# A change to a kernel

A Trainium2 kernel in raw Bass for eight cores. Each change is traced through the code before it is run; then its result is given, and at the end why.

## The inputs

From the reference program:

~~~python
kernel_name = 'mk_sandwich_d1_jaxref_2048_5f0d7f'
def setup_inputs(seed: int = 0):
    np.random.seed(seed)
    _w = jnp.asarray
    def _L0_attn_setup():
        import jax, jax.numpy as jnp
        import numpy as np
        import math
        D = 256
        N = 2048
        B = 8
        N_PLUS_1 = 2048
        key = jax.random.key(seed)
        k1, k2, k3, k4, k5 = jax.random.split(key, 5)
        scale = 1.0 / math.sqrt(D)
        return {'Z_in': jax.random.normal(k1, (B, D + 1, N), dtype=jnp.float32), 'A_l': jax.random.normal(k2, (D, D), dtype=jnp.float32) * scale, 'r_l': jax.random.normal(k3, (1,), dtype=jnp.float32), 'B_l': jax.random.normal(k4, (D, D), dtype=jnp.float32) * scale, 'C_l': jax.random.normal(k5, (D, D), dtype=jnp.float32) * scale}
    _L0_attn_in = _L0_attn_setup()
    def _L0_ffn_setup():
        import jax, jax.numpy as jnp
        import numpy as np
        HIDDEN = 2048
        INTER = 5632
        B, S = (2, 2048)
        def _ternary(key, shape):
            return jax.random.randint(key, shape, -1, 2).astype(jnp.float32)
        key = jax.random.key(seed)
        ks = jax.random.split(key, 7)
        x = jax.random.normal(ks[0], (B, S, HIDDEN), dtype=jnp.float32)
        gate_w = _ternary(ks[1], (INTER, HIDDEN))
        up_w = _ternary(ks[2], (INTER, HIDDEN))
        down_w = _ternary(ks[3], (HIDDEN, INTER))
        gate_s = jax.random.uniform(ks[4], (INTER,), minval=0.01, maxval=0.1, dtype=jnp.float32)
        up_s = jax.random.uniform(ks[5], (INTER,), minval=0.01, maxval=0.1, dtype=jnp.float32)
        down_s = jax.random.uniform(ks[6], (HIDDEN,), minval=0.01, maxval=0.1, dtype=jnp.float32)
        return {'x': x, 'gate_w': gate_w, 'up_w': up_w, 'down_w': down_w, 'gate_s': gate_s, 'up_s': up_s, 'down_s': down_s}
    _L0_ffn_in = _L0_ffn_setup()
    _d = {
        "L0_attn_Z_in": _L0_attn_in["Z_in"],
        "L0_attn_A_l": _L0_attn_in["A_l"],
        "L0_attn_r_l": _L0_attn_in["r_l"],
        "L0_attn_B_l": _L0_attn_in["B_l"],
        "L0_attn_C_l": _L0_attn_in["C_l"],
        "L0_ffn_gate_w": _L0_ffn_in["gate_w"],
        "L0_ffn_up_w": _L0_ffn_in["up_w"],
        "L0_ffn_down_w": _L0_ffn_in["down_w"],
        "L0_ffn_gate_s": _L0_ffn_in["gate_s"],
        "L0_ffn_up_s": _L0_ffn_in["up_s"],
        "L0_ffn_down_s": _L0_ffn_in["down_s"],
    }
    _x0 = _d["L0_attn_Z_in"]
    _d["L0_attn_Z_in"] = jax.random.normal(jax.random.fold_in(jax.random.key(seed), 1), (4, 2048, 2048), dtype=_x0.dtype)
    del _x0
    return _d
~~~

## The kernel

This version passes the check below. Parts that the changes do not touch are left out, as marked.

~~~python
from contextlib import ExitStack
import numpy as np
import ml_dtypes
import concourse.bass as bass
import concourse.mybir as mybir
from concourse.bass_utils import run_bass_kernel_spmd
F32 = mybir.dt.float32
BF16 = mybir.dt.bfloat16
AF = mybir.ActivationFunctionType
ALU = mybir.AluOpType
AX = mybir.AxisListType
P = 128
D = 2048
R = 1024
DT = R // P
NT = D // P
MQ = 512
NQ = D // MQ
J = 256
II = 5632
IT = II // P
# ... lines 22 to 36 stand in the diff
        5: (S1, T1), 6: (S2, T2), 7: (S3, T3)}
C_RL, C_MK, C_OM, C_LM, C_GS, C_US = 0, 1, 9, 17, 18, 62
C_N = 106
def build_nc():
    nc = bass.Bass("TRN2", target_bir_lowering=False,
                   dynamic_dma_scratch_size=4096)
    t_x = nc.dram_tensor("x", [R, D], F32, kind="ExternalInput")
    t_xtop = nc.dram_tensor("xtop", [J, D], F32, kind="ExternalInput")
    t_bc = nc.dram_tensor("bc", [P, 3, 2, J], F32, kind="ExternalInput")
# ... lines 46 to 54 stand in the diff
        return stack.enter_context(nc.sbuf_tensor(name, shape, dtype))
    cpk = sb("cpks", [P, C_N])
# ... lines 57 to 94 left out
    def views(size, *groups):
        out = []
        for group in groups:
            with ExitStack() as s:
# ... lines 99 to 128 stand in the diff
        return ps[:, b, :].bitcast(BF16)
    T0B, TRB, LNB = (0, 1, 2, 3), (4, 5), (6, 7)
    def sem(name):
        return es.enter_context(nc.semaphore(name))
    d_xt = [[sem(f"d_xt{jt}{k}") for k in range(2)] for jt in range(2)]
    d_bc, d_idm, d_cpk, d_amx = sem("d_bc"), sem("d_idm"), sem("d_cpk"), sem("d_amx")
# ... lines 135 to 141 stand in the diff
    p_g, p_v, p_s, p_xt, p_m, p_l = (sem(n) for n in (
        "p_g", "p_v", "p_s", "p_xt", "p_m", "p_l"))
    p_pl, p_p, p_d = sem("p_pl"), sem("p_p"), sem("p_d")
    v_eps, v_idle, v_own, v_mv, v_nb, v_xn, v_v, v_att = (sem(n) for n in (
        "v_eps", "v_idle", "v_own", "v_mv", "v_nb", "v_xn", "v_v", "v_att"))
    v_xt, v_st, v_nmu, v_ss, v_epi, v_va, v_x1, v_vb, v_ng, v_l = (
        sem(n) for n in ("v_xt", "v_st", "v_nmu", "v_ss", "v_epi", "v_va",
# ... lines 149 to 154 stand in the diff
        sem(n) for n in ("a_g", "a_own", "a_rx", "a_xn", "a_v", "a_att",
                         "a_xt", "a_amx", "a_cast", "a_sd"))
# ... lines 157 to 162 stand in the diff
                   if 8 * q + p <= n)
        if n % 8 in ATT_A[n // 8]:
# ... lines 165 to 175 left out
    def pn(m, k):
        if k in (1, 2):
            if m == 2:
                return k
            return 2 + 7 * (m - 3) + {1: 4, 2: 6}[k]
        if m == NM - 1:
            return 2 + 7 * (m - 2) + {6: 1, 5: 2, 7: 3, 4: 4, 3: 5}[k]
        return 2 + 7 * (m - 2) + {6: 1, 5: 2, 7: 3, 4: 5, 3: 7}[k]
# ... lines 184 to 191 left out
    def hn(gi, h):
        if gi < 2:
            return 1 + gi + 2 * h
        return 4 * (gi // 2) + {(0, 0): 1, (1, 1): 2, (1, 0): 3,
                                (0, 1): 4}[(gi % 2, h)]
# ... lines 197 to 203 stand in the diff
    LI_H = {2: (0, 0), 7: (1, 1), 4: (1, 0), 3: (0, 1)}
    LAST = DT - 1
# ... lines 206 to 219 stand in the diff
            e.dma_start(xr[:, i % 4, :],
                        t_x.ap()[dt * P:(dt + 1) * P, :]).then_inc(
                            d_xl[i % 4], 16)
        def store_x1(i):
            dt = ORD[i]
            e.wait_ge(v_x1, i + 1)
            e.dma_start(t_y.ap()[dt * P:(dt + 1) * P, :],
                        xr[:, i % 4, :]).then_inc(d_sp[i], 16)
        for k, (lo, hi) in enumerate([(0, R), (R, D)]):
            for jt in range(2):
                e.dma_start(xr[:, 2 + jt, lo:hi],
                            t_xtop.ap()[jt * P:(jt + 1) * P, lo:hi]).then_inc(
# ... lines 232 to 237 left out
        e.dma_start(stg[:, 2, :, :], t_bc.ap()[:, 2]).then_inc(d_amx, 16)
# ... lines 239 to 242 left out
        for p in range(DT):
            store_x1(p)
            if p < 4:
                e.wait_ge(d_sp[p], 16)
                e.wait_ge(a_lnf, p + 1)
                load_x(p + 4)
        e.wait_ge(p_p, pn(NM - 3, 3))
        e.dma_start(dsB[:, :], t_ds.ap()).then_inc(d_ds, 16)
# ... lines 251 to 325 stand in the diff
            for _ in range(n):
                e.matmul(ps[:, 3, :], att[:, NT - 1, 0:P],
                         att[:, NT - 1, 0:MQ], start=True, stop=True)
# ... lines 329 to 349 left out
        def score_mm(q, nt):
            n = 8 * q + nt // 2
            bk = pair_bank(n) + nt % 2
# ... lines 353 to 396 left out
        def xt_tr(i, g):
# ... lines 398 to 417 left out
            for k in range(8):
                nt = g * 8 + k
                if dt >= 2:
                    bk = ((2, 3) if i == 0 else TRB)[g]
# ... lines 422 to 432 left out
        def ltr(i):
            for g in range(2):
                if g == 0:
                    e.wait_ge(a_lnf, i + 1)
# ... lines 437 to 448 left out
        def plain(m, gi, h, bk):
            for ht in range(HT):
                t = e.matmul(
                    ps[:, bk, :],
                    wr[:, m, gi * 2 + ht // 8, (ht % 8) * P:(ht % 8 + 1) * P],
                    bop[:, (B11, B21, B12, B22)[2 * h + ht // 8], ht % 8, :],
                    start=(ht == 0), stop=(ht == HT - 1))
            t.then_inc(p_pl, 1)
# ... lines 457 to 463 stand in the diff
                    e.wait_ge(a_xt, 8)
                elif m == 3:
                    e.wait_ge(v_l, 8)
                else:
                    e.wait_ge(v_j, jn(m - 2, 3))
            elif k == 2:
                if m == 2:
                    e.wait_ge(v_xt, 8)
                else:
                    e.wait_ge(v_j, jn(m - 1, 2))
            elif k == 6:
                e.wait_ge(v_ws, wn(m, 2))
                e.wait_ge(a_c, cn(m, 1))
                if m == 2:
                    e.wait_ge(v_ts, 11)
            elif k == 5:
                if m == 2:
                    e.wait_ge(a_l, 8)
                elif (m - 1) % 2:
                    e.wait_ge(v_h, hn(m - 1, 0))
# ... lines 484 to 490 stand in the diff
            elif k == 4:
                e.wait_ge(a_c, cn(m, 7))
                if m == 2:
# ... lines 494 to 525 stand in the diff
        e.wait_ge(d_bc, 16)
        for kt in range(2):
            for it in range(2):
                t = e.matmul(ps[:, LNB[kt], 0:J],
                             bcb[:, 1, it, kt * P:(kt + 1) * P],
# ... lines 531 to 542 left out
        def spread(i, q, lo, nt):
            if nt < lo:
                return
            at = -(-(nt - lo) * NT // (NT - lo))
# ... lines 547 to 603 left out
        e.wait_ge(a_s, 1)
        plain(0, 0, 1, 0)
        e.wait_ge(v_h, 1)
        plain(0, 1, 1, 1)
        e.wait_ge(a_s, 2)
        plain(1, 0, 1, 2)
# ... lines 610 to 641 stand in the diff
                bk = 4 * (tt % 2) + hc
                if tt == 1:
                    e.wait_ge(*((v_j, jn(NM - 2, 3)), (v_j, jn(NM - 1, 2)),
# ... lines 645 to 657 stand in the diff
        def mine(ins):
# ... lines 659 to 662 left out
        def chunk(i, c):
# ... lines 664 to 667 left out
            e.bn_stats(bn6[:, c, :],
                       xr[:, i % 4, c * MQ:(c + 1) * MQ]).then_inc(v_st, 1)
        def ends(i):
# ... lines 671 to 680 left out
            if dt < 2:
# ... lines 682 to 688 left out
                e.scalar_tensor_tensor(
                    sS[:, dt:dt + 1], cpk[:, C_MK + dt:C_MK + dt + 1], rl,
                    sS[:, dt:dt + 1], ALU.mult, ALU.add).then_inc(v_ss, 1)
            else:
                if i == 0:
                    e.wait_ge(d_cpk, 16)
                e.tensor_tensor(
                    sS[:, dt:dt + 1], cpk[:, C_MK + dt:C_MK + dt + 1], rl,
                    ALU.mult).then_inc(v_ss, 1)
        def v_out(q, banks):
            e.wait_ge(p_v, 2 * q + 2)
            e.tensor_copy(V[:, 1, q * MQ:(q + 1) * MQ],
                          ps[:, banks[1], :]).then_inc(v_v, 1)
        def att_out(n):
# ... lines 703 to 705 left out
            bk = pair_bank(n)
            e.wait_ge(p_s, n + 1)
            e.tensor_scalar_max(
                att[:, 2 * p:2 * p + 2, q * MQ:(q + 1) * MQ],
                ps[:, bk:bk + 2, :], 0.0).then_inc(v_att, 1)
            if n == 31:
                e.wait_ge(v_att, att_by(n)[1] - 1)
                e.tensor_scalar(att[:, NT - 1, D - 1:D], att[:, NT - 1, D - 1:D],
                                cpk[:, C_LM:C_LM + 1], None,
                                ALU.mult).then_inc(v_att, 1)
        def xt_out(i):
            e.wait_ge(p_xt, 2 * i + 2)
            if ORD[i] >= 2:
                src = bank16(3 if i == 0 else TRB[1])
            else:
                src = ps[:, 6:8, :].rearrange("p b c -> p (b c)")
            e.tensor_copy(xT[:, i % 3, 8:16, :],
                          src.rearrange("p (k c) -> p k c", c=P)).then_inc(
                              v_xt, 1)
        def epi(i, q):
# ... lines 726 to 728 left out
            if q == 0:
# ... lines 730 to 732 left out
                if i > 1:
                    e.wait_ge(v_x1, i - 1)
# ... lines 735 to 747 left out
        def norm_a_var(i):
# ... lines 749 to 753 left out
            e.scalar_tensor_tensor(
                va[:, c], q1s[:, c], 1.0 / D, va[:, c],
                ALU.mult, ALU.add).then_inc(v_va, 1)
        def x1(i):
# ... lines 758 to 760 left out
            e.scalar_tensor_tensor(
                xr[:, i % 4, :], vp[:, i % 2, :], rN[:, c], xr[:, i % 4, :],
                ALU.mult, ALU.add, accum_out=s2a[:, c]).then_inc(v_x1, 1)
        def norm_b(i):
            dt = ORD[i]
            c = slice(dt, dt + 1)
            e.wait_ge(v_x1, i + 1)
# ... lines 768 to 774 left out
            e.scalar_tensor_tensor(
                vb[:, c], q2a[:, c], 1.0 / D, vb[:, c],
                ALU.mult, ALU.add).then_inc(v_vb, 1)
            e.wait_ge(a_r2, i + 1)
            e.scalar_tensor_tensor(
                ng2[:, c], s2a[:, c], -1.0 / D, r2[:, c],
                ALU.mult, ALU.mult).then_inc(v_ng, 1)
# ... lines 782 to 789 left out
        def t_sums(i):
# ... lines 791 to 793 left out
            for k, (out, in0, in1) in enumerate(
                    ((T1, B12, B11), (T2, B22, T1), (T4, B21, T2))):
                if k:
                    e.wait_ge(v_ts, 3 * (i - 4) + k)
                e.tensor_tensor(
                    bop[:, out, :, o:o + P], bop[:, in0, :, o:o + P],
# ... lines 800 to 824 stand in the diff
            bk = 5 if k == 2 else b_bk
            e.wait_ge(p_p, pn(m, 5 if k == 7 else k))
            e.wait_ge(a_c, cn(m, {2: 1, 7: 7, 3: 6}[k]))
            e.tensor_tensor(tmp[:, slot, :], tmp[:, slot, :], ps[:, bk, :],
                            ALU.add).then_inc(v_j, 1)
            if m % 2:
# ... lines 831 to 845 stand in the diff
            for jt in range(2):
                e.wait_ge(d_xt[jt][k], 16)
                for c in (2 * k, 2 * k + 1):
                    mine(e.bn_stats(bnx[:, jt, c, :],
                                    xr[:, 2 + jt, c * MQ:(c + 1) * MQ]))
# ... lines 851 to 857 left out
        e.scalar_tensor_tensor(nbx[:, :], mvx[:, 1, 0:1], -1.0, rx[:, 1:2],
                               ALU.mult, ALU.mult).then_inc(v_nb, 1)
        for q in range(NQ):
            qs = slice(q * MQ, (q + 1) * MQ)
            e.tensor_scalar(Xn[:, 0, qs], xr[:, 2, qs], mvx[:, 0, 0:1],
                            rx[:, 0:1], ALU.subtract, ALU.mult).then_inc(
# ... lines 864 to 963 left out
        for gi in range(2):
            e.wait_ge(p_pl, 2 + 2 * gi)
            gated(gi, 0, 2 + gi, ps[:, 1 + 2 * gi, :])
# ... lines 967 to 973 stand in the diff
            gated(gi, 1, 2 + gi, ps[:, 2 + gi, :])
# ... lines 975 to 1014 stand in the diff
            mine(e.tensor_scalar_mul(nmW[:, c], wsum[:, c], -1.0 / D))
            mine(e.scalar_tensor_tensor(
                vw[:, c], wsum[:, c], -1.0 / (D * D), wsum[:, c],
                ALU.mult, ALU.mult))
# ... lines 1019 to 1023 left out
        def variance(tt):
            c = slice(tt, tt + 1)
            settle()
            e.scalar_tensor_tensor(
                vw[:, c], wsq[:, c], 1.0 / D, vw[:, c],
                ALU.mult, ALU.add).then_inc(v_vw, 1)
        def bias(tt):
            c = slice(tt, tt + 1)
            e.wait_ge(a_rw, tt + 1)
            e.scalar_tensor_tensor(
                bW[:, c], nmW[:, c], rW[:, c], cN[:, c],
# ... lines 1035 to 1047 stand in the diff
        for tt in range(1, LAST):
            part(tt, 0)
# ... lines 1050 to 1065 left out
        sum_x1(6, 0, R).then_inc(v_st6, 1)
# ... lines 1067 to 1070 left out
        sum_x1(6, R, D).then_inc(v_st6, 1)
        bias(LAST)
        for k in range(4):
# ... lines 1074 to 1076 left out
            sum_x1(7, k * MQ, (k + 1) * MQ).then_inc(v_st7, 1)
    def scalar(e):
# ... lines 1079 to 1084 left out
        def v_out(q, banks):
            e.wait_ge(p_v, 2 * q + 1)
            e.copy(V[:, 0, q * MQ:(q + 1) * MQ],
                   ps[:, banks[0], :]).then_inc(a_v, 1)
        def att_out(n):
# ... lines 1090 to 1092 left out
            bk = pair_bank(n)
            e.wait_ge(p_s, n + 1)
            e.activation(att[:, 2 * p:2 * p + 2, q * MQ:(q + 1) * MQ],
                         ps[:, bk:bk + 2, :], AF.Relu).then_inc(a_att, 1)
# ... lines 1097 to 1113 left out
        def xt_out(i):
            e.wait_ge(p_xt, 2 * i + 1)
            if ORD[i] >= 2:
                src = bank16(2 if i == 0 else TRB[0])
            else:
                src = ps[:, 4:6, :].rearrange("p b c -> p (b c)")
            e.copy(xT[:, i % 3, 0:8, :],
                   src.rearrange("p (k c) -> p k c", c=P)).then_inc(a_xt, 1)
# ... lines 1122 to 1137 left out
        def square2(i):
            c = slice(ORD[i], ORD[i] + 1)
            e.wait_ge(v_x1, i + 1)
# ... lines 1141 to 1160 left out
        def silu(gi, h, q, src):
# ... lines 1162 to 1169 left out
            e.activation(sg[:, q, :], src, AF.Silu,
                         scale=cpk[:, C_GS + gi:C_GS + gi + 1]).then_inc(a_s, 1)
        def take(m, k):
            c = cn(m, k) - 1
            bk = banks_of(m)[0]
            e.wait_ge(p_p, pn(m, k))
            if c >= 4:
                m0, k0 = 2 + (c - 4) // 3, (2, 3, 7)[(c - 4) % 3]
                li, h = LI_H[k0]
                gi = 2 * (m0 // 2) + li
                e.wait_ge(*((v_h, hn(gi, h)) if m0 % 2 else (a_s, sn(gi, h))))
            e.copy(tmp[:, c % 4, :], ps[:, bk, :]).then_inc(a_c, 1)
        def joined(m, k):
            if m % 2 == 0:
                li, h = LI_H[k]
# ... lines 1185 to 1189 left out
        for kt in range(2):
            e.wait_ge(p_g, kt + 1)
            e.copy(gT[:, kt, :], ps[:, LNB[kt], 0:J]).then_inc(a_g, 1)
# ... lines 1193 to 1207 left out
        for p in range(8):
# ... lines 1209 to 1215 left out
            elif p == 6:
                e.wait_ge(d_amx, 16)
                e.copy(amixb[:, :, :], stg[:, 2, :, :]).then_inc(a_amx, 1)
# ... lines 1219 to 1266 left out
        for gi in range(2):
            e.wait_ge(p_pl, 1 + 2 * gi)
# ... lines 1269 to 1271 left out
        joined(2, 2)
        for gi in range(2):
# ... lines 1274 to 1279 stand in the diff
            if m + 1 < NM:
                take(m + 1, 1)
                if m % 2 == 0:
                    e.wait_ge(p_p, pn(m, 4))
# ... lines 1284 to 1296 stand in the diff
            e.wait_ge(v_vw, tt + 1)
            mine(e.activation(lnW[:, c], vw[:, c], AF.Ln, bias=eps_c[:, :]))
            settle()
            e.activation(rW[:, c], lnW[:, c], AF.Exp,
                         scale=-0.5).then_inc(a_rw, 1)
        def normed(tt, k):
# ... lines 1303 to 1309 stand in the diff
            rstd(tt - 1)
            normed(tt - 1, None)
# ... lines 1312 to 1331 left out
def kernel(L0_attn_Z_in, L0_attn_A_l, L0_attn_r_l, L0_attn_B_l, L0_attn_C_l,
# ... lines 1333 to 1335 left out
    Z = np.asarray(L0_attn_Z_in, dtype=f32)
# ... lines 1337 to 1342 left out
    down_w = np.asarray(L0_ffn_down_w, dtype=f32)
# ... lines 1344 to 1346 left out
    def pack_w(w):
        return w.T.reshape(HT, P, IT, P).transpose(2, 1, 0, 3).reshape(
            IT, P, D)
    def two(m):
        return m.reshape(2, P, J).transpose(1, 0, 2)
    gu = np.stack([pack_w(gate_w), pack_w(up_w)])
# ... lines 1353 to 1359 stand in the diff
    in_maps = []
    for c in range(8):
        b, h = c // 2, c % 2
        xr = np.ascontiguousarray(Z[b, h * R:(h + 1) * R, :])
# ... lines 1364 to 1389 left out
~~~

## The check

Each version is built for the chip and then run in the instruction-level simulator with its race detector on. The run must end, and the outputs must be finite and agree with the reference within bounds. A version can fail by a data race, a semaphore race, a deadlock, NaN or inf, wrong values, a read of memory that it has not written, or a refusal by the build. The simulator fills memory that was never written with NaN and refuses most reads of bytes that still belong to an earlier tile.

## Change 1, to the kernel above

~~~diff
--- before.py
+++ after.py
@@ -22,15 +22,15 @@
 HT = D // P
 EPS = 1e-5
 ORD = [2, 3, 0, 1, 4, 5, 6, 7]
-BLKS = [4] * 9 + [8]
+BLKS = [6] * 6 + [8]
 BASE = [sum(BLKS[:b]) for b in range(len(BLKS))]
 NB = len(BLKS)
 WS = 3
-HS = 8
-DS = 6
+HS = 10
 NM = IT
 A11, A12, A21, A22, S1, S2, S4 = range(7)
 S3 = A21
+Q11, Q12, Q22 = range(3)
 B11, B21, B12, B22, T1, T2, T4 = range(7)
 T3 = B12
 PROD = {1: (A11, B11), 2: (A12, B21), 3: (S4, B22), 4: (A22, T4),
@@ -46,9 +46,10 @@
     t_cpk = nc.dram_tensor("cpk", [P, C_N], F32, kind="ExternalInput")
     t_idm = nc.dram_tensor("idm", [P, 2, P], BF16, kind="ExternalInput")
     t_gu = nc.dram_tensor("gu", [NM, P, 4, R], F32, kind="ExternalInput")
-    t_dw = nc.dram_tensor("dw", [II, D], F32, kind="ExternalInput")
+    t_dw = nc.dram_tensor("dw", [2, IT, P, 2, MQ], F32, kind="ExternalInput")
     t_ds = nc.dram_tensor("dsr", [P, D], F32, kind="ExternalInput")
     t_y = nc.dram_tensor("y", [R, D], F32, kind="ExternalOutput")
+    t_c21 = nc.dram_tensor("c21", [4, P, R], F32, kind="Internal")
     es = ExitStack()
     glob = ExitStack()
     def sb(name, shape, dtype=F32, stack=glob):
@@ -99,30 +100,37 @@
                 out.append([sb(n, sh, dt, s) for n, sh, dt in group])
         sb(f"hold{nc.sbuf_base}", [P, size // 4])
         return out
-    ((vp, lc, pc), (stg,), (hdn, tmp, sg)) = views(
+    ((vp, lc, pc), (stg,), (hdn, tmp)) = views(
         28672,
         [("vp", [P, 2, D], F32), ("lc", [P, 2, D], BF16),
          ("pc", [P, D], BF16)],
         [("stg", [P, 3, 2, J], F32)],
-        [("hdn", [P, HS, R], BF16), ("tmp", [P, 4, MQ], F32),
-         ("sg", [P, 4, MQ], BF16)])
-    ((att,), (acc,)) = views(
-        65536, [("att", [P, NT, D], BF16)], [("acc", [P, DT, D], F32)])
-    ((bop,), (_, bcb, amixb, gT, Xn, V), (x1r, junk)) = views(
-        57344,
-        [("bop", [P, 7, 8, MQ], BF16)],
+        [("hdn", [P, HS, R], BF16), ("tmp", [P, 4, MQ], F32)])
+    ((_, bcb, amixb, gT, Xn, V, _, att),
+     (bop, _, acch, stage, dT),
+     (x1r, junk, _, accl), (_, dwm)) = views(
+        122880,
         [("padA", [P, 32768 // 4], F32),
          ("bcb", [P, 2, 2, J], BF16), ("amixb", [P, 2, J], BF16),
          ("gT", [P, 2, J], BF16),
-         ("Xn", [P, 2, D], BF16), ("V", [P, 2, D], BF16)],
-        [("x1r", [P, 2, D], F32), ("junk", [P, D], BF16)])
-    ((_, xT, xr), (wr, dwb), (dwx1, _, dsB, dwx0)) = views(
-        67584,
-        [("padB", [P, 22528 // 4], F32), ("xT", [P, 3, NT, P], BF16),
+         ("Xn", [P, 2, D], BF16), ("V", [P, 2, D], BF16),
+         ("padD", [P, 4096 // 4], F32), ("att", [P, NT, D], BF16)],
+        [("bop", [P, 7, 8, MQ], BF16), ("padH", [P, 4, R], F32),
+         ("acch", [P, 4, D], F32), ("stage", [P, 2, MQ], F32),
+         ("dT", [P, 3, 3, MQ], BF16)],
+        [("x1r", [P, 2, D], F32), ("junk", [P, D], BF16),
+         ("padE", [P, 20480 // 4], F32), ("accl", [P, 2, 4, R], F32)],
+        [("padG", [P, 110592 // 4], F32), ("dwm", [P, 2, 2, 2, MQ], BF16)])
+    ((_, xT, xr), (wr, ws, sg, dwr, dS), (_, dwl), (_, dsB)) = views(
+        70656,
+        [("padB", [P, 24576 // 4], F32), ("xT", [P, 3, NT, P], BF16),
          ("xr", [P, 4, D], F32)],
-        [("wr", [P, WS, 7, R], BF16), ("dwb", [P, DS, D], BF16)],
-        [("dwx1", [P, D], BF16), ("padC", [P, 24576 // 4], F32),
-         ("dsB", [P, D], F32), ("dwx0", [P, D], BF16)])
+        [("wr", [P, WS, 4, R], BF16), ("ws", [P, 2, 2, R], BF16),
+         ("sg", [P, 4, MQ], BF16), ("dwr", [P, 2, 6, 2, MQ], BF16),
+         ("dS", [P, 3, 3, MQ], BF16)],
+        [("padF", [P, 36864 // 4], F32), ("dwl", [P, 6, 2, 2, MQ], BF16)],
+        [("padC", [P, 16384 // 4], F32), ("dsB", [P, D], F32)])
+    acc22 = accl[:, 1, :, :]
     psum = ExitStack()
     ps = psum.enter_context(nc.psum_tensor("ps", [P, 8, MQ], F32))
     def bank16(b):
@@ -135,7 +143,9 @@
     d_xl = [sem(f"d_xl{s}") for s in range(4)]
     d_sp = [sem(f"d_sp{i}") for i in range(DT)]
     d_w = [sem(f"d_w{s}") for s in range(WS)]
-    d_dw = [sem(f"d_dw{s}") for s in range(DS)]
+    d_dw = [sem(f"d_dw{j}") for j in range(2)]
+    d_dl = [sem(f"d_dl{j}") for j in range(2)]
+    d_c, d_cl = sem("d_c"), sem("d_cl")
     d_ds, d_xo6, d_xo7 = sem("d_ds"), sem("d_xo6"), sem("d_xo7")
     d_ya = sem("d_ya")
     d_y = [sem(f"d_y{k}") for k in range(4)]
@@ -149,6 +159,7 @@
                          "v_x1", "v_vb", "v_ng", "v_l"))
     v_ts, v_t3, v_ws, v_j, v_h, v_a = (sem(n) for n in (
         "v_ts", "v_t3", "v_ws", "v_j", "v_h", "v_a"))
+    v_w4, v_dt, v_ds = sem("v_w4"), sem("v_dt"), sem("v_ds")
     v_p, v_sc, v_vw, v_bw, v_st6, v_st7 = (sem(n) for n in (
         "v_p", "v_sc", "v_vw", "v_bw", "v_st6", "v_st7"))
     a_g, a_own, a_rx, a_xn, a_v, a_att, a_xt, a_amx, a_cast, a_sd = (
@@ -157,6 +168,7 @@
     a_sq1, a_rn, a_sq2, a_r2, a_lnf, a_l, a_s, a_c = (sem(n) for n in (
         "a_sq1", "a_rn", "a_sq2", "a_r2", "a_lnf", "a_l", "a_s", "a_c"))
     a_sqw, a_rw, a_nrm = sem("a_sqw"), sem("a_rw"), sem("a_nrm")
+    a_st = sem("a_st")
     ATT_A = [(0, 2, 3, 5, 7), (0, 2, 4, 6), (0, 2, 4, 6), (0, 2, 4, 6)]
     def att_by(n):
         on_a = sum(p in ATT_A[q] for q in range(4) for p in range(8)
@@ -197,7 +209,7 @@
     def sn(gi, h):
         return {(0, 1): 4, (1, 1): 5, (2, 0): 3}.get((gi, h), hn(gi, h))
     def wn(m, k):
-        return 4 * (m - 2) + k
+        return 3 * (m - 2) + k
     def banks_of(m):
         r = 2 * (m - 2)
         return (4, 6, 7)[r % 3], (4, 6, 7)[(r + 1) % 3]
@@ -206,14 +218,34 @@
     LB = NB - 1
     def blk_of(gi):
         return next(k for k in range(NB) if gi < BASE[k] + BLKS[k])
-    def dw_at(gi):
-        return {IT - 2: dwx0, IT - 1: dwx1}.get(gi, dwb[:, gi % DS, :])
-    def downs(m):
-        b = blk_of(2 * (m // 2))
+    def w_at(m, k):
+        if k in (S1, S4):
+            return ws[:, m % 2, 0, :]
+        if k == S2:
+            return ws[:, m % 2, 1, :]
+        return wr[:, m % WS, k, :]
+    def dw_row(gi, hc):
+        k = gi - BASE[LB]
+        t = dwl[:, k] if k < 6 else dwm[:, k - 6]
+        return t[:, hc % 2, hc // 2, :]
+    def unit(m):
+        b = blk_of(m)
         n = m - BASE[b]
-        if b == 0 or n > 3:
-            return b, []
-        return b, [(), (0, 1, 2), (3, 4, 5), (6, 7)][n]
+        return None if b == 0 or n > 3 else 4 * (b - 1) + n
+    STEPS = ((A11, B11), (A12, B21), (S2, T2), (S1, T1), (S3, T3), (S4, B22),
+             (A22, T4))
+    UNITS = 4 * LB
+    STEP_V = {0: 1, 1: 2, 2: 3, 3: 4, 4: 5, 5: 6}
+    def row(tt, lo=0, hi=D):
+        if tt < 4:
+            t = acch[:, tt, lo:hi]
+        elif hi - lo == D:
+            return accl[:, :, tt - 4, :]
+        else:
+            t = accl[:, lo // R, tt - 4, lo % R:lo % R + hi - lo]
+        return halves(t) if hi - lo == D else t
+    def halves(t):
+        return t.rearrange("p (d c) -> p d c", d=2)
     def sync(e):
         def load_x(i):
             dt = ORD[i]
@@ -251,75 +283,82 @@
         e.wait_ge(p_p, pn(NM - 1, 3))
         e.wait_ge(d_sp[6], 16)
         e.dma_start(x1r[:, 0, :], t_y.ap()[6 * P:7 * P, :]).then_inc(d_xo6, 16)
+        e.wait_ge(d_c, 16 * UNITS)
+        e.dma_start(accl[:, 0, :, :],
+                    t_c21.ap().rearrange("t p c -> p t c")).then_inc(d_cl, 16)
         e.wait_ge(d_sp[7], 16)
         e.dma_start(x1r[:, 1, :], t_y.ap()[7 * P:8 * P, :]).then_inc(d_xo7, 16)
         for k in range(2):
             e.wait_ge(v_st6, k + 1)
             e.dma_start(t_y.ap()[6 * P:7 * P, k * R:(k + 1) * R],
-                        acc[:, 6, k * R:(k + 1) * R]).then_inc(d_y[k], 16)
+                        row(6, k * R, (k + 1) * R)).then_inc(d_y[k], 16)
         for k in range(4):
             ks = slice(k * MQ, (k + 1) * MQ)
             e.wait_ge(v_st7, k + 1)
             e.dma_start(t_y.ap()[7 * P:8 * P, ks],
-                        acc[:, 7, ks]).then_inc(d_y[k], 16)
+                        row(7, k * MQ, (k + 1) * MQ)).then_inc(d_y[k], 16)
         e.wait_ge(d_ya, 96)
         for k in range(4):
             e.wait_ge(d_y[k], 32 if k < 2 else 16)
     def gpsimd(e):
         def load_w(m):
-            e.dma_start(wr[:, m % WS, 0:4, :], t_gu.ap()[m]).then_inc(
+            e.dma_start(wr[:, m % WS, :, :], t_gu.ap()[m]).then_inc(
                 d_w[m % WS], 16)
-        def load_dw(gi):
-            e.dma_start(dw_at(gi)[:, :],
-                        t_dw.ap()[gi * P:(gi + 1) * P, :]).then_inc(
-                            d_dw[gi % DS], 16)
+        def load_dw(b, j):
+            for p in range(3):
+                gi = BASE[b] + 2 * p
+                e.dma_start(
+                    dwr[:, j, 2 * p:2 * p + 2, :, :],
+                    t_dw.ap()[j, gi:gi + 2].rearrange(
+                        "t p d c -> p t d c")).then_inc(d_dw[j], 16)
+        def load_row(k, j):
+            dst = dwl[:, k] if k < 6 else dwm[:, k - 6]
+            e.dma_start(dst, t_dw.ap()[:, BASE[LB] + k].rearrange(
+                "j p d c -> p j d c")).then_inc(d_dl[j], 16)
         e.wait_ge(d_xt[0][0], 16)
         e.dma_start(bcb[:, :, :, :], t_bc.ap()[:, 0:2]).then_inc(d_bc, 16)
         e.wait_ge(d_xl[3], 16)
         load_w(0)
         load_w(1)
+        load_w(2)
         e.wait_ge(p_m, MIX_N[(7, 3)])
-        e.wait_ge(d_sp[4], 16)
-        e.wait_ge(a_lnf, 5)
-        load_w(2)
-        for gi in range(4):
-            e.wait_ge(d_sp[5 + gi // 2], 16)
-            e.wait_ge(a_lnf, 6 + gi // 2)
-            load_dw(gi)
-        e.wait_ge(p_pl, 7)
-        load_w(3)
-        e.wait_ge(p_pl, 8)
-        load_w(4)
+        for j in range(2):
+            e.wait_ge(d_sp[5 + j], 16)
+            e.wait_ge(a_lnf, 6 + j)
+            load_dw(0, j)
+            e.wait_ge(p_pl, 6 + 2 * j)
+            load_w(3 + j)
         for m in range(2, NM):
-            b = blk_of(2 * (m // 2))
+            b = blk_of(m)
+            n = m - BASE[b]
+            u = unit(m)
             if m + 3 < NM:
                 e.wait_ge(p_p, pn(m, 3))
                 load_w(m + 3)
-            if m == 2:
-                e.wait_ge(d_sp[7], 16)
-                e.wait_ge(a_lnf, 8)
-                load_dw(4)
-                load_dw(5)
-            if b > 0 and m - BASE[b] == 3:
-                for li in range(BLKS[b - 1]):
-                    gi = BASE[b - 1] + li + DS
-                    if gi < BASE[-1] + 2:
-                        e.wait_ge(p_d, 8 * blk_of(gi - DS) + 8)
-                        load_dw(gi)
-            if m == NM - 4:
-                for gi in range(BASE[-1] + 2, IT - 2):
-                    e.wait_ge(p_d, 8 * blk_of(gi - DS) + 8)
-                    load_dw(gi)
-            if m == NM - 3:
-                e.wait_ge(p_p, pn(m, 3))
-                load_dw(IT - 2)
-            if m == NM - 2:
-                e.wait_ge(p_p, pn(m, 3))
-                load_dw(IT - 1)
+            if u is not None:
+                e.wait_ge(a_st, u + 1)
+                dst = t_c21.ap()[2 * (n % 2):2 * (n % 2) + 2, :,
+                                 (n // 2) * MQ:(n // 2 + 1) * MQ].rearrange(
+                                     "t p c -> p t c")
+                if b == 1:
+                    e.dma_start(dst, stage[:, :, :]).then_inc(d_c, 16)
+                else:
+                    e.dma_start(dst, stage[:, :, :],
+                                accum_op=ALU.add).then_inc(d_c, 16)
+                if n % 2 == 1:
+                    e.wait_ge(p_d, 7 * (u + 1))
+                    if b < LB:
+                        load_dw(b, n // 2)
+                    elif n == 1:
+                        for k in range(3):
+                            load_row(k, 0)
+                    else:
+                        for k in range(3, 8):
+                            load_row(k, 1)
         for tt in range(6):
             e.wait_ge(a_nrm, tt + 1)
             e.wait_ge(d_sp[ORD.index(tt)], 16)
-            e.dma_start(t_y.ap()[tt * P:(tt + 1) * P, :], acc[:, tt, :],
+            e.dma_start(halves(t_y.ap()[tt * P:(tt + 1) * P, :]), row(tt),
                         accum_op=ALU.add).then_inc(d_ya, 16)
     def tensor(e):
         def idle(n):
@@ -457,7 +496,7 @@
         def product(m, k):
             a_bk, b_bk = banks_of(m)
             bk = {2: 5, 5: b_bk, 3: b_bk}.get(k, a_bk)
-            ws, bs = PROD[k]
+            wk, bs = PROD[k]
             if k == 1:
                 e.wait_ge(d_w[m % WS], 16 * (m // WS + 1))
                 if m == 2:
@@ -484,7 +523,7 @@
                 else:
                     e.wait_ge(a_s, sn(m, 0))
             elif k == 7:
-                e.wait_ge(v_ws, wn(m, 4))
+                e.wait_ge(v_ws, wn(m, 3))
                 e.wait_ge(a_c, cn(m, 6))
                 if m == 2:
                     e.wait_ge(v_t3, 1)
@@ -494,32 +533,73 @@
                     e.wait_ge(v_ts, 12)
             else:
                 e.wait_ge(v_j, jn(m, 7))
+                e.wait_ge(v_w4, m - 1)
             for c in range(8):
                 t = e.matmul(
-                    ps[:, bk, :], wr[:, m % WS, ws, c * P:(c + 1) * P],
+                    ps[:, bk, :], w_at(m, wk)[:, c * P:(c + 1) * P],
                     bop[:, bs, c, :], start=(k in (1, 2, 5) and c == 0),
                     stop=(c == 7), skip_group_check=(k not in (1, 2)))
             t.then_inc(p_p, 1)
-        def down_mm(b, tt, gi, hc, bk):
+        def down_step(u, k):
+            b, j, tp = u // 4, u % 4 // 2, u % 2
+            first = j == 0 and tp == 0
+            if k == 0:
+                if first:
+                    e.wait_ge(v_h, hn(BASE[b] + 4, 0))
+                if tp == 0:
+                    e.wait_ge(d_dw[j], 48 * (b + 1))
+                if u:
+                    e.wait_ge(a_st, u)
+                else:
+                    e.wait_ge(a_s, 5)
+            elif k == 1:
+                if first:
+                    e.wait_ge(v_h, hn(BASE[b] + 5, 0))
+                if u:
+                    e.wait_ge(v_a, 6 * u)
+                else:
+                    e.wait_ge(v_h, 4)
+            else:
+                if tp == 0 and k != 3 and k != 5:
+                    e.wait_ge(v_dt, 4 * (2 * b + j) + {2: 2, 4: 3, 6: 4}[k])
+                if first and k == 2:
+                    e.wait_ge(v_ds, 4 * (3 * b + 2) + 2)
+                elif first and k == 4:
+                    e.wait_ge(v_ds, 4 * (3 * b + 2) + 4)
+                e.wait_ge(v_a, 6 * u + k - 1)
+            ka, kb = STEPS[k]
+            for z in range(2):
+                lo = (2 * tp + z) * P
+                for p in range(3):
+                    even, odd = (BASE[b] + 2 * p) % HS, (BASE[b] + 2 * p + 1) % HS
+                    if ka in (A11, A21):
+                        lhs = hdn[:, even, :]
+                    elif ka in (A12, A22):
+                        lhs = hdn[:, odd, :]
+                    else:
+                        lhs = dS[:, (S1, S2, S4).index(ka), p, :]
+                    if kb in (B11, B12):
+                        rhs = dwr[:, j, 2 * p, kb // B12, :]
+                    elif kb in (B21, B22):
+                        rhs = dwr[:, j, 2 * p + 1, kb // B22, :]
+                    else:
+                        rhs = dT[:, (T1, T2, T4).index(kb), p, :]
+                    at = lo + (MQ if ka in (A21, A22) else 0)
+                    t = e.matmul(
+                        ps[:, 2 * (k % 2) + z, :], lhs[:, at:at + P], rhs,
+                        start=(k in (0, 1, 3) and p == 0), stop=(p == 2),
+                        skip_group_check=True)
+            t.then_inc(p_d, 1)
+        def down_mm(tt, gi, hc, bk):
             return e.matmul(
                 ps[:, bk, :], hdn[:, gi % HS, tt * P:(tt + 1) * P],
-                dw_at(gi)[:, hc * MQ:(hc + 1) * MQ],
-                start=(gi == BASE[b]), stop=(gi == BASE[b] + BLKS[b] - 1))
+                dw_row(gi, hc),
+                start=(gi == BASE[LB]), stop=(gi == IT - 1))
         def down_needs(gi, tt):
             e.wait_ge(v_h, hn(gi, tt // 4))
-            if tt == 0:
-                e.wait_ge(d_dw[gi % DS], 16 * (gi // DS + 1))
-        def down(b, tt):
-            if b == 0 and tt == 0:
-                e.wait_ge(a_s, 5)
-            else:
-                e.wait_ge(v_a, 8 * b + tt)
-            for gi in range(BASE[b], BASE[b] + BLKS[b]):
-                if tt % 4 == 0:
-                    down_needs(gi, tt)
-                for hc in range(4):
-                    t = down_mm(b, tt, gi, hc, hc)
-            t.then_inc(p_d, 1)
+            if tt == 0 and gi == BASE[LB]:
+                e.wait_ge(d_dl[0], 48)
+                e.wait_ge(d_dl[1], 80)
         e.wait_ge(v_idle, 1)
         e.wait_ge(d_xt[0][0], 16)
         idle(17)
@@ -610,32 +690,25 @@
         e.wait_ge(v_h, 2)
         plain(1, 1, 1, 3)
         for m in range(2, NM):
-            b, ds = downs(m)
-            product(m, 6)
-            product(m, 5)
-            if ds:
-                down(b - 1, ds[0])
-            product(m, 7)
-            if m + 1 < NM:
-                product(m + 1, 1)
-                if len(ds) == 3:
-                    down(b - 1, ds[1])
-                product(m, 4)
-                product(m + 1, 2)
-                if ds:
-                    down(b - 1, ds[-1])
-                product(m, 3)
-        e.wait_ge(v_a, 8 * LB)
+            u = unit(m)
+            for k, (mm, kk) in enumerate(((m, 6), (m, 5), (m, 7), (m + 1, 1),
+                                          (m, 4), (m + 1, 2), (m, 3))):
+                if mm < NM and (m < NM - 1 or kk > 4):
+                    product(mm, kk)
+                if u is not None:
+                    down_step(u, k)
+        e.wait_ge(a_st, UNITS)
+        e.wait_ge(v_a, 6 * UNITS)
         for gi in range(BASE[LB], BASE[LB] + 6):
             down_needs(gi, 0)
             for hc in range(4):
-                down_mm(LB, 0, gi, hc, hc)
+                down_mm(0, gi, hc, hc)
         product(NM - 1, 4)
         product(NM - 1, 3)
         for gi in (IT - 2, IT - 1):
             down_needs(gi, 0)
             for hc in range(4):
-                t = down_mm(LB, 0, gi, hc, hc)
+                t = down_mm(0, gi, hc, hc)
         t.then_inc(p_d, 1)
         for tt in range(1, DT):
             for hc in range(4):
@@ -645,13 +718,13 @@
                                 (v_h, hn(IT - 1, 0)),
                                 (v_j, jn(NM - 1, 3)))[hc])
                 elif tt == 2:
-                    e.wait_ge(v_a, 8 * LB + 1)
+                    e.wait_ge(v_a, 6 * UNITS + 1)
                 else:
                     e.wait_ge(v_p, 4 * (tt - 3) + hc + 1)
                 for gi in range(BASE[LB], IT):
                     if tt == 4 and hc == 0:
                         down_needs(gi, tt)
-                    t = down_mm(LB, tt, gi, hc, bk)
+                    t = down_mm(tt, gi, hc, bk)
                 t.then_inc(p_d, 1)
     def vector(e):
         own = [0]
@@ -800,25 +873,29 @@
                     bop[:, in1, :, o:o + P], ALU.subtract).then_inc(v_ts, 1)
         def gated(gi, h, q, src):
             if gi < HS:
-                e.wait_ge(v_x1, 7 + gi // 4)
+                e.wait_ge(v_x1, min(7 + gi // 4, 8))
             else:
-                e.wait_ge(p_d, 8 * blk_of(gi - HS) + 8)
+                e.wait_ge(p_d, 28 * (blk_of(gi - HS) + 1))
             e.wait_ge(a_s, sn(gi, h))
             e.scalar_tensor_tensor(
                 hdn[:, gi % HS, h * MQ:(h + 1) * MQ], src,
                 cpk[:, C_US + gi:C_US + gi + 1], sg[:, q, :],
                 ALU.mult, ALU.mult).then_inc(v_h, 1)
         def w_sum(m, k):
-            u = wr[:, m % WS, :, :]
             out, in0, in1, op = (
                 (S1, A21, A22, ALU.add), (S2, S1, A11, ALU.subtract),
-                (S4, A12, S2, ALU.subtract), (S3, A11, A21, ALU.subtract))[k]
+                (S3, A11, A21, ALU.subtract), (S4, A12, S2, ALU.subtract))[k]
             if k == 0:
                 e.wait_ge(d_w[m % WS], 16 * (m // WS + 1))
-            elif k < 3:
-                e.wait_ge(v_ws, wn(m, k))
-            e.tensor_tensor(u[:, out, :], u[:, in0, :], u[:, in1, :],
-                            op).then_inc(v_ws, 1)
+                if m > 3:
+                    e.wait_ge(p_p, pn(m - 2, 3))
+            elif k == 1:
+                e.wait_ge(v_ws, wn(m, 1))
+            elif k == 3:
+                e.wait_ge(p_p, pn(m, 5))
+                e.wait_ge(v_ws, wn(m, 2))
+            e.tensor_tensor(w_at(m, out), w_at(m, in0), w_at(m, in1),
+                            op).then_inc(v_w4 if k == 3 else v_ws, 1)
         def join(m, k):
             a_bk, b_bk = banks_of(m)
             slot = (cn(m, {2: 1, 7: 7, 3: 6}[k]) - 1) % 4
@@ -831,15 +908,60 @@
                 li, h = LI_H[k]
                 e.wait_ge(v_j, jn(m, k))
                 gated(2 * (m // 2) + li, h, 2 * li + h, tmp[:, slot, :])
-        def down_out(b, tt):
-            dst = acc[:, tt, :].rearrange("p (a b) -> p a b", b=MQ)
-            e.wait_ge(p_d, 8 * b + tt + 1)
-            if b == 0:
-                e.tensor_copy(dst, ps[:, 0:4, :]).then_inc(v_a, 1)
+        def dw_sums(b, j, k):
+            u = 4 * b + 2 * j
+            if k == 0:
+                e.wait_ge(d_dw[j], 48 * (b + 1))
+                if u:
+                    e.wait_ge(p_d, 7 * u - 3)
+            elif k == 3:
+                if u:
+                    e.wait_ge(p_d, 7 * u)
+            if k in (1, 3):
+                e.wait_ge(v_dt, 4 * (2 * b + j) + (1 if k == 1 else 2))
+            b11, b12 = (dwr[:, j, 0:6:2, d, :] for d in range(2))
+            b21, b22 = (dwr[:, j, 1:6:2, d, :] for d in range(2))
+            out, in0, in1 = (
+                (dT[:, 0, :, :], b12, b11), (dT[:, 1, :, :], b22, dT[:, 0, :, :]),
+                (b12, b22, b12), (dT[:, 2, :, :], b21, dT[:, 1, :, :]))[k]
+            e.tensor_tensor(out, in0, in1, ALU.subtract).then_inc(v_dt, 1)
+        def hd_sums(b, p):
+            even, odd = (BASE[b] + 2 * p) % HS, (BASE[b] + 2 * p + 1) % HS
+            a11, a21 = hdn[:, even, 0:MQ], hdn[:, even, MQ:R]
+            a12, a22 = hdn[:, odd, 0:MQ], hdn[:, odd, MQ:R]
+            if p == 0:
+                if b == 0:
+                    e.wait_ge(d_sp[7], 16)
+                    e.wait_ge(a_lnf, 8)
+                else:
+                    e.wait_ge(p_d, 28 * b)
+            e.wait_ge(v_h, hn(BASE[b] + 2 * p + 1, 1))
+            e.wait_ge(v_h, hn(BASE[b] + 2 * p, 1))
+            n = 4 * (3 * b + p)
+            e.tensor_tensor(dS[:, 0, p, :], a21, a22, ALU.add).then_inc(v_ds, 1)
+            e.wait_ge(v_ds, n + 1)
+            e.tensor_tensor(dS[:, 1, p, :], dS[:, 0, p, :], a11,
+                            ALU.subtract).then_inc(v_ds, 1)
+            e.wait_ge(v_ds, n + 2)
+            e.tensor_tensor(dS[:, 2, p, :], a12, dS[:, 1, p, :],
+                            ALU.subtract).then_inc(v_ds, 1)
+            e.tensor_tensor(a21, a11, a21, ALU.subtract).then_inc(v_ds, 1)
+        def down_out(u, k):
+            b, j, tp = u // 4, u % 4 // 2, u % 2
+            o = j * MQ
+            two = slice(2 * tp, 2 * tp + 2)
+            dst = (acch[:, two, o:o + MQ], acch[:, two, R + o:R + o + MQ],
+                   acc22[:, two, o:o + MQ])[(Q11, Q11, Q12, Q22, Q22, Q12)[k]]
+            src = ps[:, 2 * (k % 2):2 * (k % 2) + 2, :]
+            e.wait_ge(p_d, 7 * u + k + 1)
+            if b == 0 and k in (0, 2, 3):
+                e.tensor_copy(dst, src).then_inc(v_a, 1)
             else:
-                e.wait_ge(v_a, 8 * (b - 1) + tt + 1)
-                e.tensor_tensor(dst, dst, ps[:, 0:4, :],
-                                ALU.add).then_inc(v_a, 1)
+                if k == 0:
+                    e.wait_ge(v_a, 6 * u)
+                elif k in (1, 4, 5):
+                    e.wait_ge(v_a, 6 * u + {1: 1, 4: 4, 5: 3}[k])
+                e.tensor_tensor(dst, dst, src, ALU.add).then_inc(v_a, 1)
         e.memset(eps_c[:, :], EPS).then_inc(v_eps, 1)
         e.memset(att[:, NT - 1, 0:MQ], 0.0).then_inc(v_idle, 1)
         for k in range(2):
@@ -967,7 +1089,7 @@
         lnt_out(7)
         t_sums(7)
         join(2, 2)
-        for k in range(4):
+        for k in range(3):
             w_sum(2, k)
         for gi in range(2):
             e.wait_ge(p_pl, 7 + gi)
@@ -975,40 +1097,60 @@
         e.tensor_tensor(bop[:, T3, :, :], bop[:, B22, :, :], bop[:, B12, :, :],
                         ALU.subtract).then_inc(v_t3, 1)
         for m in range(2, NM):
-            b, ds = downs(m)
+            b, u = blk_of(m), unit(m)
+            n = m - BASE[b]
             more = m + 1 < NM
+            if n == 0:
+                hd_sums(b - 1, 2)
             if more:
                 w_sum(m + 1, 0)
+            if u is not None:
+                down_out(u, 0)
+            if more:
                 w_sum(m + 1, 1)
-            if ds:
-                down_out(b - 1, ds[0])
+            if u is not None:
+                down_out(u, 1)
+            if n == 2 and b:
+                dw_sums(b - 1, 1, 3)
             join(m, 7)
+            w_sum(m, 3)
+            if u is not None:
+                down_out(u, 2)
+                down_out(u, 3)
             if more:
-                w_sum(m + 1, 2)
-                if len(ds) == 3:
-                    down_out(b - 1, ds[1])
                 if m % 2:
                     e.wait_ge(p_p, pn(m, 4))
                     gated(2 * (m // 2) + 1, 0, 2, ps[:, banks_of(m)[0], :])
-                w_sum(m + 1, 3)
+                w_sum(m + 1, 2)
+                if u is not None:
+                    down_out(u, 4)
                 join(m + 1, 2)
-                if ds:
-                    down_out(b - 1, ds[-1])
+                if u is not None:
+                    down_out(u, 5)
+                if n == 1 and b:
+                    for k in range(3):
+                        dw_sums(b - 1, 1, k)
                 join(m, 3)
+            if b < LB and n == 4:
+                for k in range(4):
+                    dw_sums(b, 0, k)
+            if b < LB and n == 5:
+                hd_sums(b, 0)
+                hd_sums(b, 1)
         e.wait_ge(p_p, pn(NM - 1, 4))
         gated(IT - 1, 0, 2, ps[:, banks_of(NM - 1)[0], :])
         join(NM - 1, 3)
         def part(tt, k):
             ks = slice(k * MQ, (k + 1) * MQ)
-            e.wait_ge(p_d, 8 * LB + 1 + 4 * (tt - 1) + k + 1)
-            if k == 0:
-                e.wait_ge(v_a, 8 * (LB - 1) + tt + 1)
-            e.tensor_tensor(acc[:, tt, ks], acc[:, tt, ks],
-                            ps[:, 4 * (tt % 2) + k, :],
+            at = row(tt, k * MQ, (k + 1) * MQ)
+            e.wait_ge(p_d, 7 * UNITS + 1 + 4 * (tt - 1) + k + 1)
+            if tt == 4 and k == 0:
+                e.wait_ge(d_cl, 16)
+            e.tensor_tensor(at, at, ps[:, 4 * (tt % 2) + k, :],
                             ALU.add).then_inc(v_p, 1)
             e.wait_ge(v_p, 4 * (tt - 1) + k + 1)
             e.scalar_tensor_tensor(
-                acc[:, tt, ks], acc[:, tt, ks], 1.0, dsB[:, ks], ALU.mult,
+                at, at, 1.0, dsB[:, ks], ALU.mult,
                 ALU.mult, accum_out=wpart[:, tt % 2, k:k + 1]).then_inc(v_sc, 1)
         def means(tt):
             c = slice(tt, tt + 1)
@@ -1035,13 +1177,16 @@
                 ALU.mult, ALU.add).then_inc(v_bw, 1)
         def sum_x1(tt, lo, hi):
             return e.tensor_tensor(
-                acc[:, tt, lo:hi], acc[:, tt, lo:hi], x1r[:, tt - 6, lo:hi],
+                row(tt, lo, hi), row(tt, lo, hi), x1r[:, tt - 6, lo:hi],
                 ALU.add)
-        down_out(LB, 0)
+        first = acch[:, 0, :].rearrange("p (a b) -> p a b", b=MQ)
+        e.wait_ge(p_d, 7 * UNITS + 1)
+        e.wait_ge(v_a, 6 * UNITS)
+        e.tensor_tensor(first, first, ps[:, 0:4, :], ALU.add).then_inc(v_a, 1)
         e.wait_ge(d_ds, 16)
-        e.wait_ge(v_a, 8 * LB + 1)
+        e.wait_ge(v_a, 6 * UNITS + 1)
         e.scalar_tensor_tensor(
-            acc[:, 0, :], acc[:, 0, :], 1.0, dsB[:, :], ALU.mult, ALU.mult,
+            acch[:, 0, :], acch[:, 0, :], 1.0, dsB[:, :], ALU.mult, ALU.mult,
             accum_out=wsum[:, 0:1]).then_inc(v_sc, 1)
         e.wait_ge(v_sc, 1)
         means(0)
@@ -1274,6 +1419,7 @@
             e.wait_ge(p_pl, 5 + gi)
             silu(gi, 1, 2 + gi, ps[:, gi, :])
         for m in range(2, NM):
+            u = unit(m)
             take(m, 6)
             take(m, 7)
             joined(m, 7)
@@ -1284,13 +1430,19 @@
                     silu(2 * (m // 2) + 1, 0, 2, ps[:, banks_of(m)[0], :])
                 joined(m + 1, 2)
                 joined(m, 3)
+            if u is not None:
+                e.wait_ge(p_d, 7 * u + 7)
+                if u:
+                    e.wait_ge(d_c, 16 * u)
+                e.copy(stage[:, :, :], ps[:, 0:2, :]).then_inc(a_st, 1)
         def squares(tt, k):
             ks = slice(0, D) if k is None else slice(k * MQ, (k + 1) * MQ)
             s = wsq[:, tt:tt + 1] if k is None else qpart[:, tt % 2, k:k + 1]
             e.wait_ge(v_sc, 1 + 4 * tt if k is None else 4 * tt - 2 + k)
             if tt:
                 e.wait_ge(a_sqw, tt + (k or 0))
-            e.activation(junk[:, ks], acc[:, tt, ks], AF.Square,
+            e.activation(halves(junk[:, :]) if k is None else junk[:, ks],
+                         row(tt, ks.start, ks.stop), AF.Square,
                          accum_out=s).then_inc(a_sqw, 1)
         def rstd(tt):
             c = slice(tt, tt + 1)
@@ -1303,7 +1455,8 @@
             c = slice(tt, tt + 1)
             ks = slice(0, D) if k is None else slice(k * MQ, (k + 1) * MQ)
             e.wait_ge(v_bw, tt + 1)
-            e.activation(acc[:, tt, ks], acc[:, tt, ks], AF.Identity,
+            e.activation(row(tt, ks.start, ks.stop),
+                         row(tt, ks.start, ks.stop), AF.Identity,
                          scale=rW[:, c], bias=bW[:, c]).then_inc(a_nrm, 1)
         squares(0, None)
         for tt in range(1, LAST):
@@ -1353,7 +1506,8 @@
     gu = np.ascontiguousarray(
         gu.reshape(2, IT // 2, 2, P, D).transpose(1, 0, 3, 2, 4)).reshape(
             NM, P, 4, R)
-    dw = np.ascontiguousarray(down_w.T)
+    dw = np.ascontiguousarray(
+        down_w.T.reshape(IT, P, 2, 2, MQ).transpose(3, 0, 1, 2, 4))
     ds = np.ascontiguousarray(np.broadcast_to(down_s.reshape(1, D), (P, D)))
     eye = np.eye(P, dtype=f32)
     nc = build_nc()
~~~

### Trace

1. The hunks, in order.
 - Constants: `BLKS=[6]*6+[8]`, `HS=10`; DRAM `dw` becomes `[2, IT, P, 2, MQ]`; new DRAM `c21`.
 - Views: `att`, `bop`, `acch`, `accl`, `stage`, `dT`, `dwm` share one view; `wr`, `ws`, `sg`, `dwr`, `dS`, `dwl`, `dsB` share another.
 - Semaphores: `d_dw`, `d_dl`, `d_c`, `d_cl`, `v_w4`, `v_dt`, `v_ds`, `a_st`.
 - Helpers: `wn`, `w_at`, `dw_row`, `unit`, `row`.
 - Queues: sync reloads `c21`; gpsimd gets new loads and waits; PE gets `down_step` on banks 0-3; vector gets `dw_sums`, `hd_sums`, `down_out`; scalar copies into `stage`. The host repacks `dw`.

2. View bytes.
 - View 1: `hdn` 20480 + `tmp` 8192 = 28672.
 - View 2: `bop` 0-57344, `padH` to 73728, `acch` to 106496, `stage` to 110592, `dT` to 119808. `accl` is 40960-73728, so its first half covers T2 and T4 of `bop`, and `acc22` is exactly `padH`. `dwm` 110592-118784 covers the first 8192 bytes of `dT`. `att` is 57344-122880.
 - View 3: `wr` 0-24576, `ws` to 32768, `sg` to 36864, `dwr` to 61440, `dS` to 70656. `xT` is 24576-36864; `xr` is 36864-69632.
 - The views total 222208, up 3072 from 219136. With 4096 of scratch, about 2,900 of 229376 remain for the small tensors, most of them in omitted lines, so that total cannot be formed.

3. Product scalars. S4 now overwrites S1 in `ws[:, m%2, 0]`. Product 5 reads S1, and `w_sum(m,3)` has `e.wait_ge(p_p, pn(m, 5))`. Product 3 waits `v_w4, m - 1`: one increment per m from m=2, so m=2 needs 1 and m=43 needs 42. `w_sum(m,0)` waits `pn(m-2,3)` before reusing the half. `wn = 3*(m-2)+k` matches three increments of `v_ws`. These close.

4. Is Winograd's algebra in `down_step` right?
 - Banks 0-1 get P1, then S2T2, then S3T3, then A22T4. Banks 2-3 get P2, then restart at k=3 with S1T1, then S4B22.
 - `down_out` sends P1 and P2 to Q11, U2 to Q12, S1T1 to Q22, U3 to Q22, and S1T1+S4B22 to Q12. The final banks 0-1 are C21 and go to `stage`.
 - Indices: `kb // B12` gives 0 and 1 for B11 and B12; `kb // B22` gives 0 and 1 for B21 and B22; T3 is B12 in place, as `dw_sums` k=2 writes it. The host transpose gives `[j, tile, p, d, c]`, and columns d*1024+j*512 match `acch` offsets `o` and `R+o`. The values agree.

5. PSUM reuse. Step k≥2 waits `v_a, 6*u + k - 1`, so step 2 follows the read of step 0, and step 6 follows that of step 4. Step 0 of the next unit waits `a_st, u`; step 1 waits `v_a, 6*u`. Unit 0 waits `a_s, 5` for banks 0-1 and `v_h, 4` for banks 2-3. No engine meets another on a bank. The `start` flags fall only on k=0, 1, 3, each where a new sum begins in its banks, so accumulation survives as the Trainium skill's PSUM page requires.

6. Can the queues deadlock? At m=8 (u=2) vector runs `down_out(2,0)`, `down_out(2,1)`, then `dw_sums(0,1,3)` waiting `p_d` 14, which unit 1 gave at m=7. PE step 6 of unit 2 wants `v_dt` 8, already incremented by then. `dw_sums(0,1,0)` at m=7 waits `p_d` 11, which is unit 1 step 3. Scalar's copy for u=2 waits `p_d` 21 and `d_c` 32. At m=39 (u=23) gpsimd waits `a_st` 24 and `p_d` 168, both reached. No cycle is seen.

7. Hidden slots. gi=10 reuses slot 0 and waits `p_d` 28, finished at m=9. gi=16 waits 56, finished at m=15. gi=22 waits 84, finished at m=21. For gi 8 and 9, `min(..., 8)` keeps the wait at a reachable `v_x1`. `hd_sums` waits `p_d, 28*b` before rewriting `dS`.

8. Tail. `dwl` rows 0-2 land in `dwr` half 0 after unit 21; rows 3-5 and `dwm` land after unit 23, and `d_dl` reaches 48 and 80. `dsB` at 16384-24576 is `wr` slot 2, last used by m=41, and its load waits `pn(41,3)`. `accl[:,0]` waits the last product and `d_c` 384; `part(4,0)` waits `d_cl`. `p_d` 169 is the first row, then four per row. `c21` accumulates cannot overlap: each `stage` copy waits for all earlier `d_c`. These hold.

9. First loads into reused `xr`. Bounds are `xr` slot 0: 36864-45056, slot 1 to 53248, slot 2 to 61440, slot 3 to 69632. `dwr` half 0 is 36864-49152, which is all of slot 0 and half of slot 1. Half 1 is 49152-61440, the rest of slot 1 and all of slot 2. `dS` begins at slot 3.
 - Slot 0 last holds i=4. Its store is `xr[:, i % 4, :]` with `.then_inc(d_sp[i], 16)`, so it signals `d_sp[4]`.
 - The diff removes `e.wait_ge(d_sp[4], 16)` and `e.wait_ge(a_lnf, 5)`. What remains for half 0 is `e.wait_ge(d_sp[5 + j], 16)` with j=0, so `d_sp[5]`, and `a_lnf` 6.
 - Does `a_lnf` 6 cover the loss? It covers scalar's reads of i=4, but not the store's read.

10. Does anything else wait for `d_sp[4]`? Sync waits `d_sp[p]` only for `p < 4`, then `d_sp[6]` and `d_sp[7]`. Vector's `hd_sums` waits `d_sp[7]`. Gpsimd's only wait on index 4 is in the last loop, `ORD.index(tt)` at tt=4, after the load. So `load_dw(0, 0)` writes 36864-45056 with no semaphore tying it to the end of the store's read.

11. Could the later store's completion order it? The Trainium skill's DMA page says completion is not first-in first-out per issuing engine and names the completion semaphore as the author's ordering. It also says that within one queue of one engine, a later descriptor's completion implies earlier ones finished reading. Both stores are 128-partition copies on sync, so the chip would probably read slot 0 in time. A detector that follows semaphores has no such edge. The kernel itself waits `d_sp[p]` before `load_x(p + 4)` on the same queue.

12. Other reuse of that region closes: `load_w(2)` at 16384-24576 lies inside `padB`, so its early issue needs no `xr` wait. Half 1 needs i=5 and i=6, and both `d_sp[5]` and `d_sp[6]` are waited. `dS` needs i=7, waited by `hd_sums`. Slot 0 alone lost its wait.

13. Weighing: the arithmetic, PSUM hand-offs and counts hold. The one open place is `load_dw(0, 0)` overwriting `xr` slot 0 while the store of i=4 may still be reading it. The forecast is a data race between that store and the gpsimd load. The main doubt is whether the detector counts same-queue order as an edge; lesser doubts are the unseen small tensors.

Verdict before the run: it fails with a data race (chance of passing: 36 in 100).

### Result

The version passed the check. It also gave the right result on a Trainium2 chip.

## Why change 1 passed

A near version read memory that it had not written, or went out of bounds:

~~~text
RuntimeError: Attempt to read data for sbuf tensor accl (id: 68) accessed memory that's potentially conflicting with
  - acc22 (line 56, 
~~~

From that version to this one:

~~~diff
--- before.py
+++ after.py
@@ -108,5 +108,5 @@
         [("hdn", [P, HS, R], BF16), ("tmp", [P, 4, MQ], F32)])
     ((_, bcb, amixb, gT, Xn, V, _, att),
-     (bop, acc22, acch, stage, dT),
+     (bop, _, acch, stage, dT),
      (x1r, junk, _, accl), (_, dwm)) = views(
         122880,
@@ -116,5 +116,5 @@
          ("Xn", [P, 2, D], BF16), ("V", [P, 2, D], BF16),
          ("padD", [P, 4096 // 4], F32), ("att", [P, NT, D], BF16)],
-        [("bop", [P, 7, 8, MQ], BF16), ("acc22", [P, 4, R], F32),
+        [("bop", [P, 7, 8, MQ], BF16), ("padH", [P, 4, R], F32),
          ("acch", [P, 4, D], F32), ("stage", [P, 2, MQ], F32),
          ("dT", [P, 3, 3, MQ], BF16)],
@@ -131,4 +131,5 @@
         [("padF", [P, 36864 // 4], F32), ("dwl", [P, 6, 2, 2, MQ], BF16)],
         [("padC", [P, 16384 // 4], F32), ("dsB", [P, D], F32)])
+    acc22 = accl[:, 1, :, :]
     psum = ExitStack()
     ps = psum.enter_context(nc.psum_tensor("ps", [P, 8, MQ], F32))
~~~

The likeliest break is the high half of the row sums. `row(tt)` for tt 4 to 7 reads `accl[:, 1]` at bytes 57344 to 73728. Those sums are built through `down_out` as `acc22`, and nothing else writes them before `part` reads them. The line that holds is `acc22 = accl[:, 1, :, :]`: writer and reader are one tensor, and `padH` only reserves the space in the `bop` group.

In the near version `acc22` was a separate tensor over the same bytes. `down_out` wrote it, then `part` read `accl`. The message says that reading `accl` "accessed memory that's potentially conflicting with" `acc22`. The first such read is likely `part(4, 2)`, since `accl[:, 0]` is filled by the DMA behind `d_cl`; the message does not name the instruction. The rule, from the message and the stated check, is that the simulator refuses most reads of bytes last written under another tensor's name. The address was the same, so a chip would likely have read the intended sums; not run.

The removed `d_sp[4]` wait is covered by `d_sp[5]`: both stores are 128-partition copies on sync, and the Trainium skill's DMA page says that when a later descriptor in a queue of one engine completes, an earlier one has finished reading.

The trace in hindsight. Steps 10, 11 and 13 went wrong; steps 9 and 12 state the addresses and the remaining waits correctly. Step 10 says "no semaphore tying it to the end of the store's read", yet step 11 cites the very rule that ties it: `load_dw(0, 0)` waits `d_sp[5 + j]`, which is `d_sp[5]` at 16, and sync issues `store_x1(4)` just before `store_x1(5)`, both 128-partition copies on the same engines. Overwriting slot 0 needs only the earlier read to be finished, not its write. "A detector that follows semaphores has no such edge" was assumed, not shown, and the verdict rested on it. The suspected fault is in the passing version and was not reported.

Step 2 found that "`acc22` is exactly `padH`" and stopped there. It did not ask under which name those bytes are written and read, though `acc22 = accl[:, 1, :, :]` is printed and answers it. Step 4 and step 8 likewise passed over the high half. The recounted byte sums, `p_d` counts and `d_dl` totals agree.

To carry over. When a change lays several tensors over one SBUF region, check that each byte is read under the name that last wrote it. When a store's wait is dropped, check whether a later same-queue store's completion, on the same engines, already proves the earlier read finished.
